# A change to a kernel

A Trainium2 kernel in Tile for eight cores. Each change is traced through the code before it is run; then its result is given, and at the end why.

## The inputs

From the reference program:

~~~python
kernel_name = 'mk_decoder_postln_d1_seqx_r8_316893'
~~~

The reference program's inputs, by name, type and shape, before any split over the cores:

~~~text
x: bfloat16 [4, 256, 256]
ctx_1024: bfloat16 [4, 256, 128]
L0_attn_weight_qkv: bfloat16 [768, 256]
L0_attn_weight_out: bfloat16 [256, 256]
L0_xattn_in_proj_w: bfloat16 [256, 128]
L0_xattn_conv_w: bfloat16 [256, 4]
L0_xattn_conv_b: bfloat16 [256]
L0_xattn_x_proj_w: bfloat16 [40, 256]
L0_xattn_dt_proj_w: bfloat16 [256, 8]
L0_xattn_dt_proj_b: bfloat16 [256]
L0_xattn_A_log: bfloat16 [256, 16]
L0_xattn_D: bfloat16 [256]
L0_ffn_w_gate: bfloat16 [1024, 256]
L0_ffn_w_up: bfloat16 [1024, 256]
L0_ffn_w_down: bfloat16 [256, 1024]
~~~

## The kernel

This version passes the check below.

~~~python
import ml_dtypes
import numpy as np
import concourse.bass as bass
import concourse.tile as tile
from concourse import mybir
from concourse.libnrt import (
    PhysicalAddress,
    get_dma_mask_from_physical,
    logical_to_physical_core_id,
)
F32 = mybir.dt.float32
BF = mybir.dt.bfloat16
F16 = mybir.dt.float16
ACTF = mybir.ActivationFunctionType
OP = mybir.AluOpType
AX = mybir.AxisListType
PSUM = bass.MemoryType.PSUM
MAGIC = 1536.0
CUT = (0, 32, 80, 128)
NEG = -1.0e30
def input_shard_spec():
    return {
        "x": (None, "hbm", None),
        "ctx_1024": (("core_a", "core_b"), None, None),
        "L0_xattn_dt_proj_w": ("hbm", None),
        "L0_xattn_dt_proj_b": ("hbm",),
        "L0_xattn_A_log": ("hbm", None),
        "L0_xattn_D": ("hbm",),
        "L0_ffn_w_gate": (("core_a", "core_b", "hbm"), None),
        "L0_ffn_w_up": (("core_a", "core_b", "hbm"), None),
        "L0_ffn_w_down": (None, ("core_a", "core_b", "hbm")),
    }
def _peer(arm, rank):
    base = arm.logical - arm.logical % 8
    phys = logical_to_physical_core_id(base + rank, arm.node_id_4, trn_type="TRN2")
    return PhysicalAddress.from_phys(phys), get_dma_mask_from_physical(arm.pa.phys, phys)
def kernel(tc, ins, outs):
    nc = tc.nc
    out = outs[0]
    pe, act, dve, pool, sp = nc.tensor, nc.scalar, nc.vector, nc.gpsimd, nc.sync
    core = np.arange(8)
    tab = np.zeros((8, 128, 8), np.float32)
    tab[:, :, 0] = (core % 2 == 0)[:, None]
    tab[:, :, 1] = (core % 2 == 1)[:, None]
    for m in range(4):
        tab[:, :, 2 + m] = np.where(m > core // 2, NEG, 0.0)[:, None]
    tabd = nc.inline_tensor(tab, name="core_table")
    p = np.arange(128)[:, None]
    cst = np.zeros((128, 512 + 248), np.float32)
    cst[:, :512] = (np.arange(512)[None, :] // 16) == p % 32
    cst[:, 512:] = (np.arange(248)[None, :] - 120) == p // 16
    rsel = np.arange(2048)[None, :] // 16 == p
    rseld = nc.inline_tensor(rsel.astype(np.float32).astype(ml_dtypes.bfloat16), name="rep_table")
    cstd = nc.inline_tensor(cst.astype(ml_dtypes.bfloat16), name="sel_table")
    with (
        tc.tile_pool(name="sb", bufs=1) as sb,
        tc.tile_pool(name="wk", bufs=5) as wk,
        tc.tile_pool(name="pm", bufs=3, space=PSUM) as pm,
        tc.tile_pool(name="pt", bufs=2, space=PSUM) as pt,
        tc.tile_pool(name="py", bufs=1, space=PSUM) as py,
        tc.manual_schedule(),
    ):
        def S(shape, dt, name):
            return sb.tile(shape, dt, name=name)
        def M(shape, dt):
            return pm.tile(shape, dt, name="m")
        ctx = S([128, 2, 128], BF, "ctx")
        ipw = S([128, 2, 128], BF, "ipw")
        cw = S([128, 2, 4], BF, "cw")
        cb = S([128, 2], BF, "cb")
        xpw = S([40, 256], BF, "xpw")
        dtw = S([128, 8], BF, "dtw")
        dtb = S([128, 1], BF, "dtb")
        alog = S([128, 16], BF, "alog")
        dd = S([128, 1], BF, "dd")
        tabs = S([128, 8], F32, "tabs")
        xt = S([128, 4, 256], BF, "xt")
        xb = S([128, 256], BF, "xb")
        wqkv = S([128, 6, 256], BF, "wqkv")
        wo = S([128, 2, 256], BF, "wo")
        wff = S([128, 3, 256], BF, "wff")
        gath = S([128, 7, 256], BF, "gath")
        wz = S([128, 256], BF, "wz")
        ident = S([128, 128], BF, "ident")
        identf = S([128, 128], F32, "identf")
        id16 = S([128, 128], F16, "id16")
        rfull = S([128, 2048], BF, "rfull")
        consts = S([128, 512 + 248], BF, "consts")
        selw = consts[:, 512:760]
        ones = S([128, 128], F32, "ones")
        onesb = S([128, 248], BF, "onesb")
        mgt = S([128, 1], F32, "mgt")
        ctxT = S([128, 256], BF, "ctxT")
        xin = S([128, 2, 260], BF, "xin")
        epst = S([128, 4], F32, "epst")
        lnep = S([128, 1], F32, "lnep")
        cinv = S([1, 128], F32, "cinv")
        cm = S([128, 128], BF, "cm")
        G = S([128, 2, 2, 128], BF, "G")
        nC = S([128, 2, 256], BF, "nC")
        H = S([128, 2, 128], BF, "H")
        psum_mine = S([2, 4], F32, "psum_mine")
        dAs = [S([128, 2, 256], F32, f"dA{i}") for i in range(3)]
        y = py.tile([128, 512], F32, name="y")
        def warm(n):
            for _ in range(n):
                pe.matmul(y[:, 256:512], lhsT=wz[:, 0:128], rhs=wz[:], start=True, stop=True)
        def idle(n):
            for _ in range(n):
                pe.matmul(y[:, 0:256], lhsT=wz[:, 0:128], rhs=wz[:], start=False, stop=False)
        dve.memset(wz[:], 0.0)
        dve.memset(onesb[:], 1.0)
        dve.memset(gath[:], 0.0)
        dve.memset(epst[:], 1e-5)
        dve.memset(mgt[:], MAGIC)
        dve.memset(lnep[:], float(np.log(1e-5)))
        dve.memset(cinv[:], 1.0 / 262144.0)
        dve.memset(xin[:, :, 0:4], 0.0)
        dve.memset(psum_mine[:], 0.0)
        dve.memset(ones[:], 1.0)
        dve.memset(cm[:], -1.0 / 256.0)
        dve.memset(nC[:], 1.0 / 256.0)
        for t in dAs:
            dve.memset(t[:, :, 0:1], 0.0)
        act.dma_start(out=ipw[:, 0], in_=ins["L0_xattn_in_proj_w"][0:128, :])
        sp.dma_start(out=ctx[:], in_=ins["ctx_1024"][0].rearrange("(a p) d -> p a d", p=128))
        with nc.allow_non_contiguous_dma(reason="tiny per-channel vectors"):
            pool.dma_start(out=cw[:], in_=ins["L0_xattn_conv_w"].rearrange("(a p) k -> p a k", p=128))
            pool.affine_select(
                out=ident[:], in_=onesb[:, 0:128], pattern=[[-1, 128]], compare_op=OP.is_equal,
                fill=0.0, base=0, channel_multiplier=1)
            pool.dma_start(out=cb[:], in_=ins["L0_xattn_conv_b"].rearrange("(a p) -> p a", p=128))
            pool.dma_start(out=dtb[:], in_=ins["L0_xattn_dt_proj_b"].rearrange("(p o) -> p o", o=1))
            pool.dma_start(out=alog[:], in_=ins["L0_xattn_A_log"][:, :])
        for a in range(2):
            dve.tensor_scalar(nC[:, a, a * 128:(a + 1) * 128], ident[:], -1.0, 1.0 / 256.0, op0=OP.mult, op1=OP.add)
        act.preload_act_table_set("silu_and_others")
        apid = act.partition_id()
        act.dma_start(out=tabs[:], in_=tabd[bass.ds(apid, 1), :, :].rearrange("o p k -> (o p) k"))
        act.dma_start(out=xb[:], in_=ins["x"][bass.ds(apid // 2, 1), :, :].rearrange("o p e -> (o p) e"))
        sp.dma_start(out=ipw[:, 1], in_=ins["L0_xattn_in_proj_w"][128:256, :])
        sp.dma_start(out=xpw[:], in_=ins["L0_xattn_x_proj_w"][:, :])
        with nc.allow_non_contiguous_dma(reason="tiny"):
            sp.dma_start(out=dtw[:], in_=ins["L0_xattn_dt_proj_w"][:, :])
        sp.dma_start(out=wff[:, 0, :], in_=ins["L0_ffn_w_gate"][:, :])
        sp.dma_start(out=wff[:, 1, :], in_=ins["L0_ffn_w_up"][:, :])
        sp.dma_start(out=xt[:], in_=ins["x"].rearrange("l p e -> p l e"))
        sp.dma_start(out=wqkv[:], in_=ins["L0_attn_weight_qkv"].rearrange("(a p) e -> p a e", p=128))
        sp.dma_start(out=consts[:], in_=cstd[:])
        expA = S([128, 16], BF, "expA")
        warm(10)
        psum_all = S([2, 8, 4], F32, "psum_all")
        wmine = S([128, 768], BF, "wmine")
        wall = S([128, 8, 768], BF, "wall")
        rx = S([128, 128], BF, "rx")
        x3 = S([128, 256], BF, "x3")
        ysz = S([128, 256], BF, "ysz")
        with tc.collective(
            replica_groups=[list(range(8))],
            shared_outs=[psum_all[:], wall[:], rx[:], gath[:]],
            sems=6,
        ) as cc:
            cbf = S([128, 2], F32, "cbf")
            dtbf = S([128, 1], F32, "dtbf")
            ddf = S([128, 1], F32, "ddf")
            mI = S([128, 2, 128], BF, "mI")
            mD = S([128, 2, 128], BF, "mD")
            sums = S([128, 3], F32, "sums")
            RA = S([128, 512], BF, "RA")
            def ramul(j0, j1):
                pool.tensor_tensor(
                    RA[:, j0 * 128:j1 * 128].rearrange("p (e n) -> p e n", n=16),
                    consts[:, j0 * 128:j1 * 128].rearrange("p (e n) -> p e n", n=16),
                    expA[:].unsqueeze(1).to_broadcast([128, (j1 - j0) * 8, 16]), op=OP.mult)
            dg = S([128, 2, 4, 128], BF, "dg")
            def diag(a, k0, k1, eng):
                n = k1 - k0
                eng.tensor_tensor(
                    dg[:, a, k0:k1],
                    ident[:].unsqueeze(1).to_broadcast([128, n, 128]),
                    cw[:, a, k0:k1].unsqueeze(2).to_broadcast([128, n, 128]),
                    op=OP.mult,
                )
            diag(1, 0, 4, pool)
            pool.dma_start(out=dd[:], in_=ins["L0_xattn_D"].rearrange("(p o) -> p o", o=1))
            pool.tensor_copy(cbf[:], cb[:])
            pool.tensor_copy(dtbf[:], dtb[:])
            pool.tensor_copy(id16[:], ident[:])
            pool.tensor_scalar(identf[:], ident[:], -1.0, None, op0=OP.mult)
            wT = S([128, 2, 768], BF, "wT")
            woT = S([128, 2, 256], BF, "woT")
            xT = S([128, 2, 4, 128], BF, "xT")
            xbT = S([128, 2, 128], BF, "xbT")
            def tx(a, eng):
                m = M([128, 512], BF)
                for l in range(4):
                    pe.transpose(m[:, l * 128:(l + 1) * 128], xt[:, l, a * 128:(a + 1) * 128], ident[:])
                return lambda: eng(xT[:, a].rearrange("p l n -> p (l n)"), m[:])
            def tw(a, eng):
                m = M([128, 512], BF)
                for f in range(4):
                    pe.transpose(m[:, f * 128:(f + 1) * 128], wqkv[:, f, a * 128:(a + 1) * 128], ident[:])
                return lambda: eng(wT[:, a, 0:512], m[:])
            def F(n):
                return pt.tile([128, 2, 256], F32, name=n)
            ta = [F("ra"), F("ru")]
            tb = [F("ra"), F("ru")]
            mc = M([128, 256], BF)
            mp = [M([128, 128], BF), M([128, 128], BF)]
            for a in range(2):
                pe.transpose(mc[:, a * 128:(a + 1) * 128], ctx[:, a, :], ident[:])
            for a in range(2):
                pe.transpose(mp[a][:], ipw[:, a, :], ident[:])
            ipwT = S([128, 256], BF, "ipwT")
            dve.tensor_copy(ctxT[:], mc[:])
            dve.tensor_copy(ipwT[:, 0:128], mp[0][:])
            diag(0, 0, 2, dve)
            dve.tensor_copy(ipwT[:, 128:256], mp[1][:])
            diag(0, 2, 4, dve)
            warm(2)
            pe.matmul(ta[0][:, 0, :], lhsT=ipwT[:, 0:128], rhs=ctxT[:], start=True, stop=True)
            ms = M([128, 512], BF)
            for a in range(2):
                pe.transpose(ms[:, a * 40:(a + 1) * 40], xpw[:, a * 128:(a + 1) * 128], ident[0:40, 0:40])
            pe.transpose(ms[0:8, 128:256], dtw[:], ident[:])
            pe.matmul(ta[1][:, 0, :], lhsT=ipwT[:, 128:256], rhs=ctxT[:], start=True, stop=True)
            aw = S([128, 3, 256], BF, "aw")
            def absw(j):
                act.activation(aw[:, j, :], wff[:, j, :], ACTF.Abs, accum_out=sums[:, j:j + 1])
            act.copy(xin[:, 0, 4:260], ta[0][:, 0, :])
            xpT = S([128, 2, 40], BF, "xpT")
            dtwT = S([8, 128], BF, "dtwT")
            act.copy(xpT[:].rearrange("p a k -> p (a k)"), ms[:, 0:80])
            dve.tensor_copy(dtwT[:], ms[0:8, 128:256])
            dve.tensor_copy(xin[:, 1, 4:260], ta[1][:, 0, :])
            bcw = S([128, 2, 2, 8, 16], BF, "bcw")
            absw(0)
            absw(1)
            for a in range(2):
                dve.tensor_scalar(mI[:, a, :], ident[:], tabs[:, a:a + 1], None, op0=OP.mult)
            for a in range(2):
                dve.tensor_scalar(G[:, a, a, :], ident[:], -1.0 / 256.0, tabs[:, a:a + 1], op0=OP.add, op1=OP.mult)
                dve.tensor_scalar(G[:, a, 1 - a, :], cm[:], tabs[:, a:a + 1], None, op0=OP.mult)
            u = S([128, 2, 256], BF, "u")
            for a in range(2):
                for k in range(4):
                    pe.matmul(tb[a][:, 0, :], lhsT=dg[:, a, k, :], rhs=xin[:, a, 1 + k:257 + k], start=(k == 0), stop=(k == 3))
                act.activation(u[:, a, :], tb[a][:, 0, :], ACTF.Silu, bias=cbf[:, a:a + 1])
            act.preload_act_table_set("natural_log_exp_and_others")
            wc = S([128, 2, 128], BF, "wc")
            mw_ = M([128, 2, 128], F32)
            for b in range(2):
                pe.matmul(mw_[:, b, :], lhsT=xpw[0:8, b * 128:(b + 1) * 128], rhs=dtwT[:], start=True, stop=True)
            dve.tensor_copy(wc[:], mw_[:])
            for a in range(2):
                pool.tensor_copy(
                    bcw[:, a],
                    xpT[:, a, 8:40].rearrange("p (b n) -> p b n", b=2).unsqueeze(2).to_broadcast([128, 2, 8, 16]))
            ex0 = tx(0, dve.tensor_copy)
            pool.dma_start(out=wff[:, 2, :].rearrange("p (a i) -> p a i", a=2), in_=ins["L0_ffn_w_down"].rearrange("(a p) i -> p a i", p=128))
            pool.dma_start(out=rfull[:], in_=rseld[:])
            ex0()
            mdt, mut = F("ra"), F("ru")
            md = mdt[:, 0, :]
            mu = mut[:, 0, :]
            for a in range(2):
                pe.matmul(md, lhsT=wc[:, a, :], rhs=u[:, a, :], start=(a == 0), stop=(a == 1))
            spl = S([128, 256], F32, "spl")
            splb = S([128, 256], BF, "splb")
            dlt = S([128, 256], BF, "dlt")
            mub = S([128, 256], BF, "mub")
            dve.tensor_scalar(spl[:], md, dtbf[:, 0:1], 30.0, op0=OP.add, op1=OP.min)
            act.activation(spl[:], spl[:], ACTF.Exp)
            act.activation(expA[:], alog[:], ACTF.Exp)
            act.activation(splb[:], spl[:], ACTF.Ln, bias=1.0)
            mb = F("ra")
            for j in range(2):
                for a in range(2):
                    pe.matmul(mb[:, j, :], lhsT=bcw[:, a, j].rearrange("p e n -> p (e n)"), rhs=u[:, a, :], start=(a == 0), stop=(a == 1))
            for a in range(2):
                pe.matmul(mu, lhsT=mI[:, a, :], rhs=u[:, a, :], start=(a == 0), stop=(a == 1))
            dve.tensor_scalar(dlt[:], md, dtbf[:, 0:1], None, op0=OP.add)
            mx_ = M([128, 256], BF)
            for a in range(2):
                pe.transpose(mx_[:, a * 128:(a + 1) * 128], xb[:, a * 128:(a + 1) * 128], ident[:])
            dve.tensor_copy(mub[:], mu)
            for a in range(2):
                dve.tensor_scalar(H[:, a, :], mI[:, 1 - a, :], -1.0 / 256.0, None, op0=OP.add)
            ramul(0, 1)
            ramul(2, 4)
            ramul(1, 2)
            et0 = tw(0, dve.tensor_copy)
            et1 = tw(1, act.copy)
            warm(7)
            ddu = S([128, 2, 256], BF, "ddu")
            bc = S([128, 2, 256], BF, "bc")
            dve.tensor_tensor(ddu[:, 0, :], dlt[:], splb[:], op=OP.max)
            act.copy(bc[:], mb[:])
            absw(2)
            dve.tensor_tensor(ddu[:, 1, :], ddu[:, 0, :], mub[:], op=OP.mult)
            et0()
            pool.tensor_copy(ddf[:], dd[:])
            pool.tensor_scalar(mD[:, 1, :], mI[:, 1, :], ddf[:, 0:1], None, op0=OP.mult)
            pool.dma_start(out=wo[:], in_=ins["L0_attn_weight_out"].rearrange("(a p) e -> p a e", p=128))
            reps = {}
            CH = [(0, 1)] + [(2 + 2 * i, 2) for i in range(7)] + [(1, 1)]
            def rep(c):
                t = [F("ra"), F("ru")]
                reps[c] = t
                g0, n = CH[c]
                for k in (1, 0) if c else (0, 1):
                    for i in range(n):
                        g = g0 + i
                        q, j = g // 4, g % 4
                        qs = slice(32 * q, 32 * q + 32)
                        if k and c > 2:
                            pe.matmul(t[k][:, i, :], lhsT=rfull[:, g * 128:(g + 1) * 128], rhs=ddu[:, k, :], start=True, stop=True)
                            continue
                        w = consts if k else RA
                        pe.matmul(t[k][:, i, :], lhsT=w[qs, j * 128:(j + 1) * 128], rhs=ddu[qs, k, :], start=True, stop=True)
            hcs, dBs, hs_, hvs = {}, {}, {}, {}
            def acta(c):
                t = reps[c]
                n = CH[c][1]
                dA = dAs[c % 3]
                act.activation(dA[:, 0:n, 1:256], t[0][:, 0:n, 1:256], ACTF.Exp, scale=-1.0)
            def actr(c):
                n = CH[c][1]
                dr = wk.tile([128, 2, 256], BF, name="dr")
                act.copy(dr[:, 0:n], reps[c][1][:, 0:n])
                hs_[c] = dr
            def dbm(c):
                n = CH[c][1]
                dB = wk.tile([128, 2, 256], BF, name="dB")
                dBs[c] = dB
                src = hs_[c] if c > 0 else reps[c][1]
                dve.tensor_tensor(dB[:, 0:n], src[:, 0:n], bc[:, 0:1, :].to_broadcast([128, n, 256]), op=OP.mult)
            def scan(c, eng):
                dA, dB = dAs[c % 3], dBs[c]
                n = CH[c][1]
                h = wk.tile([128, 2, 256], BF, name="h")
                dve.tensor_tensor_scan(
                    h[:, 0:n].rearrange("p i t -> p (i t)"), dA[:, 0:n].rearrange("p i t -> p (i t)"),
                    dB[:, 0:n].rearrange("p i t -> p (i t)"), 0.0, op0=OP.mult, op1=OP.add)
                hvs[c] = h
                if eng is not None:
                    hcm(c, eng)
            def hcm(c, eng):
                n, h = CH[c][1], hvs[c]
                hc = wk.tile([128, 2, 256], BF, name="hc")
                eng.tensor_tensor(hc[:, 0:n], h[:, 0:n], bc[:, 1:2, :].to_broadcast([128, n, 256]), op=OP.mult)
                hcs[c] = hc
            def ymm(c):
                g0, n = CH[c]
                for i in range(n):
                    g = g0 + i
                    pe.matmul(y[:, 0:256], lhsT=selw[:, 120 - 8 * g:248 - 8 * g], rhs=hcs[c][:, i, :], start=False, stop=(c == 6 and i == 1))
            def tv(eng):
                m = M([128, 2, 256], BF)
                for a in range(2):
                    for f in range(2):
                        pe.transpose(m[:, a, f * 128:(f + 1) * 128], wqkv[:, 4 + f, a * 128:(a + 1) * 128], ident[:])
                return lambda: eng(wT[:, :, 512:768], m[:])
            def two(eng):
                m = M([128, 2, 256], F32)
                for f in range(2):
                    for o in range(2):
                        pe.matmul(m[:, f, :], lhsT=wo[:, o, f * 128:(f + 1) * 128], rhs=nC[:, o, :], start=(o == 0), stop=(o == 1))
                return lambda: eng(woT[:], m[:])
            s = S([128, 4, 16], F32, "s")
            mx = S([128, 16], F32, "mx")
            def score():
                m = M([128, 4, 16], F32)
                pe.matmul(m[:], lhsT=ones[0:1, 0:128], rhs=tabs[0:1, 2:6].unsqueeze(2).to_broadcast([1, 4, 16]), start=True, stop=False)
                for l in range(4):
                    for f in range(2):
                        pe.matmul(m[:, l, f * 8:(f + 1) * 8], lhsT=prod[:, f, l, :], rhs=selw[:, 120:128], start=False, stop=(l == 3 and f == 1))
                return m
            def smax0(m):
                dve.tensor_reduce(mx[:], m[:].rearrange("p m h -> p h m"), axis=AX.X, op=OP.max)
            def smax1(m):
                dve.tensor_tensor(s[:], m[:], mx[:].unsqueeze(1).to_broadcast([128, 4, 16]), op=OP.subtract)
            def sexp():
                act.activation(s[:], s[:], ACTF.Exp)
            def soft0():
                dve.tensor_reduce(mx[:], s[:].rearrange("p m h -> p h m"), axis=AX.X, op=OP.add)
            def soft1():
                dve.reciprocal(mx[:], mx[:])
            def soft2():
                dve.tensor_tensor(s[:], s[:], mx[:].unsqueeze(1).to_broadcast([128, 4, 16]), op=OP.mult)
            pv = S([128, 4, 256], BF, "pv")
            def pvm(l2):
                m = M([128, 2, 256], F32)
                for i in range(2):
                    for a in range(2):
                        pe.matmul(m[:, i, :], lhsT=xT[:, a, l2 * 2 + i, :], rhs=wT[:, a, 512:768], start=(a == 0), stop=(a == 1))
                vb = S([128, 2, 256], BF, f"vb{l2}")
                def ev():
                    act.copy(vb[:], m[:])
                def mul(eng):
                    eng.tensor_tensor(
                        pv[:, 2 * l2:2 * l2 + 2, :].rearrange("p l (h d) -> p (l h) d", d=16),
                        vb[:].rearrange("p l (h d) -> p (l h) d", d=16),
                        s[:, 2 * l2:2 * l2 + 2, :].rearrange("p l h -> p (l h)").unsqueeze(2).to_broadcast([128, 32, 16]), op=OP.mult)
                return ev, mul
            oT = S([128, 2, 128], BF, "oT")
            def otr():
                mo = M([128, 2, 128], F32)
                for f in range(2):
                    for l in range(4):
                        pe.matmul(mo[:, f, :], lhsT=pv[:, l, f * 128:(f + 1) * 128], rhs=ident[:], start=(l == 0), stop=(l == 3))
                act.copy(oT[:], mo[:])
            lns = {}
            x1 = S([128, 256], F32, "x1")
            sz = S([128, 256], F32, "sz")
            hold = {}
            def oproj():
                m = M([128, 256], F32)
                hold["x1p"] = m
                for a in range(2):
                    pe.matmul(m[:], lhsT=xbT[:, a, :], rhs=nC[:, a, :], start=(a == 0), stop=False)
                for f in range(2):
                    pe.matmul(m[:], lhsT=oT[:, f, :], rhs=woT[:, f, :], start=False, stop=(f == 1))
            def x1sz():
                nx = hold["x1p"]
                sq1 = S([128, 256], BF, "sq1")
                ss1 = S([128, 1], F32, "ss1")
                rs = S([128, 1], F32, "rs1")
                act.activation(sq1[:], nx[:], ACTF.Square, accum_out=ss1[:])
                act.activation(rs[:], ss1[:], ACTF.Ln, scale=1.0 / 256.0, bias=epst[:, 0:1])
                act.activation(rs[:], rs[:], ACTF.Exp, scale=-0.5)
                act.activation(sz[:], nx[:], ACTF.Exp, scale=rs[:, 0:1])
                act.activation(x1[:], nx[:], ACTF.Copy, scale=rs[:, 0:1])
                act.activation(sz[:], sz[:], ACTF.Ln, bias=1.0)
                act.activation(sz[:], sz[:], ACTF.Exp, scale=-1.0)
            ws = S([128, 3], F32, "ws")
            rws = S([128, 3], F32, "rws")
            wq = S([128, 3, 256], F16, "wq")
            def wscale():
                cc.wait_inc(cc.sems[0], inc0, acquire=[psum_all[:]])
                mt = M([128, 32], F32)
                pe.matmul(mt[:], lhsT=cinv[:], rhs=psum_all[0:1].rearrange("p r k -> p (r k)"), start=True, stop=True)
                return mt
            def wquant0(j):
                dve.tensor_scalar(wq[:, j, :], wff[:, j, :], rws[:, j:j + 1], MAGIC, op0=OP.mult, op1=OP.add)
            def wquant1():
                dve.tensor_scalar(wq[:], wq[:], MAGIC + 1.0, MAGIC - 1.0, op0=OP.min, op1=OP.max)
            def wtrans():
                m = M([128, 6, 128], F16)
                for j in range(6):
                    pe.transpose(m[:, j, :], wq[:, j // 2, (j % 2) * 128:(j % 2 + 1) * 128], id16[:])
                return m
            def wsend(m):
                act.activation(wmine[:], m[:].rearrange("p j i -> p (j i)"), ACTF.Copy, bias=-MAGIC)
                hold["inc1"] = cc.remote_dma_broadcast_einops(wall[:], wmine[:], remote_sem=cc.sems[1], repeat="R p f -> S p R f")
            ac = act.copy
            rep(0)
            acta(0)
            dbm(0)
            dve.tensor_copy(xbT[:].rearrange("p a n -> p (a n)"), mx_[:, 0:256])
            rep(1)
            warm(2)
            mS = M([2, 4], F32)
            pe.matmul(mS[:, 0:3], lhsT=ones[:, 0:2], rhs=sums[:], start=True, stop=True)
            actr(1)
            acta(1)
            act.activation(psum_mine[:, 0:3], mS[:, 0:3], ACTF.Copy, bias=32768.0e-5)
            inc0 = cc.remote_dma_broadcast_einops(psum_all[:], psum_mine[:], remote_sem=cc.sems[0], repeat="R p f -> S p R f")
            et1()
            ex1 = tx(1, dve.tensor_copy)
            rep(2)
            warm(2)
            scan(0, pool)
            dbm(1)
            ex1()
            qT = S([128, 2, 128], BF, "qT")
            mq = M([128, 2, 128], F32)
            for f in range(2):
                for a in range(2):
                    pe.matmul(mq[:, f, :], lhsT=wT[:, a, f * 128:(f + 1) * 128], rhs=xbT[:, a, :], start=(a == 0), stop=(a == 1))
            actr(2)
            acta(2)
            prod = S([128, 2, 4, 128], BF, "prod")
            def kprod(f):
                m = M([128, 4, 128], F32)
                kb = S([128, 4, 128], BF, f"kb{f}")
                for a in range(2):
                    pe.matmul(m[:].rearrange("p l n -> p (l n)"), lhsT=wT[:, a, 256 + f * 128:384 + f * 128], rhs=xT[:, a].rearrange("p l n -> p (l n)"), start=(a == 0), stop=(a == 1))
                act.copy(kb[:], m[:])
                pool.tensor_tensor(prod[:, f], kb[:], qT[:, f, :].unsqueeze(1).to_broadcast([128, 4, 128]), op=OP.mult)
            scan(1, None)
            dbm(2)
            dve.tensor_scalar(mD[:, 0, :], mI[:, 0, :], ddf[:, 0:1], None, op0=OP.mult)
            act.activation(qT[:], mq[:], ACTF.Copy, scale=0.25)
            kprod(0)
            kprod(1)
            rep(3)
            actr(3)
            acta(3)
            scan(2, None)
            mt = wscale()
            dve.tensor_reduce(ws[:], mt[:].rearrange("p (r k) -> p k r", r=8)[:, 0:3, :], axis=AX.X, op=OP.add)
            dbm(3)
            dve.reciprocal(rws[:], ws[:])
            hcm(1, pool)
            hcm(2, pool)
            e2 = tv(ac)
            e2()
            rep(4)
            for a in range(2):
                pe.matmul(y[:, 0:256], lhsT=mD[:, a, :], rhs=u[:, a, :], start=(a == 0), stop=False)
            rep(5)
            scan(3, None)
            actr(4)
            acta(4)
            actr(5)
            sm = score()
            wquant0(0)
            smax0(sm)
            wquant0(1)
            smax1(sm)
            sexp()
            wquant0(2)
            dbm(4)
            ve0, vm0 = pvm(0)
            ve1, vm1 = pvm(1)
            rep(6)
            ve0()
            ve1()
            acta(5)
            actr(6)
            soft0()
            wquant1()
            soft1()
            soft2()
            mw = wtrans()
            ymm(0)
            vm0(pool)
            vm1(pool)
            scan(4, None)
            hcm(3, pool)
            hcm(4, pool)
            acta(6)
            dbm(5)
            dbm(6)
            wsend(mw)
            rep(7)
            actr(7)
            e1 = two(ac)
            e1()
            rep(8)
            actr(8)
            ymm(1)
            scan(5, pool)
            ymm(2)
            otr()
            dbm(7)
            acta(7)
            acta(8)
            oproj()
            scan(6, pool)
            dbm(8)
            x1sz()
            idle(2)
            ymm(3)
            idle(2)
            ymm(4)
            idle(3)
            ymm(5)
            idle(3)
            scan(7, None)
            scan(8, None)
            hcm(7, dve)
            hcm(8, dve)
            dve.tensor_tensor(sz[:], sz[:], x1[:], op=OP.mult)
            ymm(7)
            ymm(8)
            ymm(6)
            m2 = M([128, 256], F32)
            pe.matmul(m2[:], lhsT=identf[:], rhs=x1[:], start=True, stop=False)
            dve.scalar_tensor_tensor(ysz[:], y[:, 0:256], -1.0, sz[:], op0=OP.mult, op1=OP.mult)
            for t in (m2,):
                for a in range(2):
                    pe.matmul(t[:], lhsT=ysz[:, a * 128:(a + 1) * 128], rhs=G[:, a].rearrange("p k c -> p (k c)"), start=False, stop=False)
            for arm in tc.SwitchCoreId([mybir.EngineType.Pool], n=256):
                r = arm.logical % 8
                pa_, mask = _peer(arm, r ^ 1)
                cc.remote_dma(
                    rx[:], ysz[:, (1 - r % 2) * 128:(2 - r % 2) * 128], remote_sem=cc.sems[2],
                    pid=pa_.pnc, routing_id=pa_.rid, dma_engine_mask=mask)
            cc.wait_inc(cc.sems[2], 16, acquire=[rx[:]])
            for t in (m2,):
                pe.matmul(t[:], lhsT=rx[:], rhs=H[:].rearrange("p k c -> p (k c)"), start=False, stop=True)
            warm(15)
            sq = S([128, 256], BF, "sq")
            ss = S([128, 1], F32, "ss")
            lv2 = S([128, 1], F32, "lv2")
            sd2 = S([128, 1], F32, "sd2")
            rs2 = S([128, 1], F32, "rs2")
            x2 = S([128, 256], F32, "x2")
            dm = S([128, 1], F32, "dm")
            act.activation(sq[:], m2[:], ACTF.Square, accum_out=ss[:])
            dve.tensor_reduce(dm[:], m2[:], axis=AX.X, op=OP.max, apply_absolute_value=True)
            act.activation(lv2[:], ss[:], ACTF.Ln, scale=1.0 / 256.0, bias=epst[:, 0:1])
            act.activation(sd2[:], lv2[:], ACTF.Exp, scale=0.5, bias=lnep[:, 0:1])
            act.activation(rs2[:], lv2[:], ACTF.Exp, scale=-0.5)
            act.preload_act_table_set("silu_and_others")
            xs = S([128, 1], F32, "xs")
            dve.scalar_tensor_tensor(xs[:], dm[:], 1.0 / 127.0, sd2[:], op0=OP.mult, op1=OP.add)
            k1 = S([128, 1], F32, "k1")
            dve.reciprocal(k1[:], xs[:])
            xq = S([128, 256], F16, "xq")
            dve.tensor_scalar(xq[:], m2[:], k1[:, 0:1], MAGIC, op0=OP.mult, op1=OP.add)
            act.activation(x2[:], m2[:], ACTF.Copy, scale=rs2[:, 0:1])
            m = M([128, 256], F16)
            for a in range(2):
                pe.transpose(m[:, a * 128:(a + 1) * 128], xq[:, a * 128:(a + 1) * 128], id16[:])
            sgu = S([128, 2], F32, "sgu")
            dve.tensor_scalar(sgu[:], ws[:, 0:2], xs[:, 0:1], rs2[:, 0:1], op0=OP.mult, op1=OP.mult)
            xqT = S([128, 2, 128], BF, "xqT")
            dve.tensor_scalar(xqT[:].rearrange("p a n -> p (a n)"), m[:], -MAGIC, None, op0=OP.add)
            cc.wait_inc(cc.sems[1], hold["inc1"], acquire=[wall[:]])
            ep = S([128, 1], F32, "ep")
            h1 = S([128, 1028], F32, "h1")
            gs = S([128, 1024], F32, "gs")
            hm = S([128, 2], F32, "hm")
            ts = [[pt.tile([128, 256], F32, name=n) for n in ("ra", "ru")] for c in range(2)] + [[M([128, 256], F32), M([128, 256], F32)]]
            ts.append([pt.tile([128, 256], F32, name=n) for n in ("ra", "ru")])
            def hred(c):
                dve.tensor_reduce(h1[:, 1024:1025], h1[:, c * 256:(c + 1) * 256], axis=AX.X, op=OP.max, apply_absolute_value=True)
            rsg = S([128, 1], F32, "rsg")
            r23 = S([128, 1], F32, "r23")
            dve.reciprocal(rsg[:], sgu[:, 1:2])
            pool.tensor_scalar(ep[:], rsg[:], 1e-5, None, op0=OP.mult)
            pool.tensor_tensor(r23[:], rsg[:], rws[:, 2:3], op=OP.mult)
            def gup(c, w):
                for a in range(2):
                    pe.matmul(ts[c][w][:], lhsT=xqT[:, a, :], rhs=wall[:, 2 * c:2 * c + 2, w * 256 + a * 128:w * 256 + (a + 1) * 128], start=(a == 0), stop=(a == 1))
            def sil(c):
                act.activation(gs[:, c * 256:(c + 1) * 256], ts[c][0][:], ACTF.Silu, scale=sgu[:, 0:1])
            def hmul(c):
                sl = slice(c * 256, (c + 1) * 256)
                dve.tensor_tensor(h1[:, sl], ts[c][1][:], gs[:, sl], op=OP.mult)
            gup(0, 0)
            sil(0)
            gup(0, 1)
            hmul(0)
            hred(0)
            gup(1, 0)
            sil(1)
            gup(2, 0)
            sil(2)
            gup(1, 1)
            hmul(1)
            gup(3, 0)
            sil(3)
            gup(2, 1)
            hmul(2)
            gup(3, 1)
            hmul(3)
            dve.tensor_reduce(hm[:, 0:1], h1[:, 256:1025], axis=AX.X, op=OP.max, apply_absolute_value=True)
            warm(20)
            hs = S([128, 1], F32, "hs")
            dve.scalar_tensor_tensor(hs[:], hm[:, 0:1], 1.0 / 127.0, ep[:], op0=OP.mult, op1=OP.add)
            k2 = S([128, 1], F32, "k2")
            dve.reciprocal(k2[:], hs[:])
            hq = S([128, 1024], F16, "hq")
            hqT = S([128, 8, 128], BF, "hqT")
            dve.tensor_scalar(hq[:, 0:256], h1[:, 0:256], k2[:, 0:1], MAGIC, op0=OP.mult, op1=OP.add)
            rso = S([128, 1], F32, "rso")
            eso = S([128, 1], F32, "eso")
            x2s = S([128, 256], BF, "x2s")
            pool.tensor_tensor(rso[:], k2[:], r23[:], op=OP.mult)
            pool.tensor_scalar(x2s[:], x2[:], rso[:, 0:1], None, op0=OP.mult)
            pool.tensor_scalar(eso[:], rso[:], rso[:, 0:1], 1e-5, op0=OP.mult, op1=OP.mult)
            act.activation(hq[:, 768:1024], h1[:, 768:1024], ACTF.Identity, scale=k2[:, 0:1], bias=mgt[:, 0:1])
            dve.tensor_scalar(hq[:, 256:768], h1[:, 256:768], k2[:, 0:1], MAGIC, op0=OP.mult, op1=OP.add)
            hb = [M([128, 256], F16), M([128, 512], F16), M([128, 256], F16)]
            where = {0: (0, 0), 1: (0, 1), 6: (2, 0), 7: (2, 1)} | {j: (1, j - 2) for j in range(2, 6)}
            for j in (0, 1, 6, 7, 2, 3, 4, 5):
                k, o = where[j]
                pe.transpose(hb[k][:, o * 128:(o + 1) * 128], hq[:, j * 128:(j + 1) * 128], id16[:])
            dve.tensor_scalar(hqT[:, 0:2].rearrange("p j n -> p (j n)"), hb[0][:], -MAGIC, None, op0=OP.add)
            act.activation(hqT[:, 6:8].rearrange("p j n -> p (j n)"), hb[2][:], ACTF.Copy, bias=-MAGIC)
            dve.tensor_scalar(hqT[:, 2:6].rearrange("p j n -> p (j n)"), hb[1][:], -MAGIC, None, op0=OP.add)
            act.preload_act_table_set("natural_log_exp_and_others")
            st3 = S([128, 6], F32, "st3")
            mv3 = S([128, 2], F32, "mv3")
            rs3 = S([128, 1], F32, "rs3")
            m3 = pt.tile([128, 256], F32, name="ra")
            for r in (0, 1, 6, 7, 2, 3, 4, 5):
                pe.matmul(m3[:], lhsT=hqT[:, r, :], rhs=wall[:, r, 512:768], start=(r == 0), stop=(r == 5))
                if r == 7:
                    pe.matmul(m3[:], lhsT=ident[:], rhs=x2s[:], start=False, stop=False)
            dve.bn_stats(st3[:], m3[:])
            dve.bn_aggr(mv3[:], st3[:])
            act.activation(rs3[:], mv3[:, 1:2], ACTF.Ln, bias=eso[:, 0:1])
            act.activation(rs3[:], rs3[:], ACTF.Exp, scale=-0.5)
            dve.tensor_scalar(x3[:], m3[:], mv3[:, 0:1], rs3[:, 0:1], op0=OP.subtract, op1=OP.mult)
            for arm in tc.SwitchCoreId([mybir.EngineType.Pool], n=256):
                r = arm.logical % 8
                if r == 0:
                    for q in range(3):
                        cc.wait_inc(cc.sems[3 + q], 3 * 16 + 4 * 8, acquire=[gath[CUT[q]:CUT[q + 1]]])
                else:
                    pa_, mask = _peer(arm, 0)
                    for q in range(3):
                        cc.remote_dma(
                            gath[CUT[q]:CUT[q + 1], r - 1, :], x3[CUT[q]:CUT[q + 1], :], remote_sem=cc.sems[3 + q],
                            pid=pa_.pnc, routing_id=pa_.rid, dma_engine_mask=mask)
        ov = out[:, :, :].rearrange("b (h p) f -> p (b h) f", p=128)
        act.dma_start(out=ov[:, 0, :], in_=x3[:])
        for q, eng in enumerate((sp, act, sp)):
            eng.dma_start(out=ov[CUT[q]:CUT[q + 1], 1:8, :], in_=gath[CUT[q]:CUT[q + 1]])
~~~

## The check

Each version is built for the chip and then run in the instruction-level simulator with its race detector on. The run must end, and the outputs must be finite and agree with the reference within bounds. A version can fail by a data race, a semaphore race, a deadlock, NaN or inf, wrong values, a read of memory that it has not written, or a refusal by the build. The simulator fills memory that was never written with NaN and refuses most reads of bytes that still belong to an earlier tile. Tile gives a tile its slot at its first write; tiles of one tag take their slots in the order in which the code first writes them, while other ready work may be reordered; a deadlock over slots is found when the kernel is built.

## Change 1, to the kernel above

~~~diff
--- before.py
+++ after.py
@@ -577,9 +577,11 @@
             ymm(8)
             ymm(6)
             m2 = M([128, 256], F32)
-            pe.matmul(m2[:], lhsT=identf[:], rhs=x1[:], start=True, stop=False)
+            m2b = M([128, 256], F32)
+            for t in (m2, m2b):
+                pe.matmul(t[:], lhsT=identf[:], rhs=x1[:], start=True, stop=False)
             dve.scalar_tensor_tensor(ysz[:], y[:, 0:256], -1.0, sz[:], op0=OP.mult, op1=OP.mult)
-            for t in (m2,):
+            for t in (m2, m2b):
                 for a in range(2):
                     pe.matmul(t[:], lhsT=ysz[:, a * 128:(a + 1) * 128], rhs=G[:, a].rearrange("p k c -> p (k c)"), start=False, stop=False)
             for arm in tc.SwitchCoreId([mybir.EngineType.Pool], n=256):
@@ -589,28 +591,26 @@
                     rx[:], ysz[:, (1 - r % 2) * 128:(2 - r % 2) * 128], remote_sem=cc.sems[2],
                     pid=pa_.pnc, routing_id=pa_.rid, dma_engine_mask=mask)
             cc.wait_inc(cc.sems[2], 16, acquire=[rx[:]])
-            for t in (m2,):
+            for t in (m2, m2b):
                 pe.matmul(t[:], lhsT=rx[:], rhs=H[:].rearrange("p k c -> p (k c)"), start=False, stop=True)
             warm(15)
             sq = S([128, 256], BF, "sq")
             ss = S([128, 1], F32, "ss")
-            lv2 = S([128, 1], F32, "lv2")
             sd2 = S([128, 1], F32, "sd2")
             rs2 = S([128, 1], F32, "rs2")
             x2 = S([128, 256], F32, "x2")
             dm = S([128, 1], F32, "dm")
-            act.activation(sq[:], m2[:], ACTF.Square, accum_out=ss[:])
-            dve.tensor_reduce(dm[:], m2[:], axis=AX.X, op=OP.max, apply_absolute_value=True)
-            act.activation(lv2[:], ss[:], ACTF.Ln, scale=1.0 / 256.0, bias=epst[:, 0:1])
-            act.activation(sd2[:], lv2[:], ACTF.Exp, scale=0.5, bias=lnep[:, 0:1])
-            act.activation(rs2[:], lv2[:], ACTF.Exp, scale=-0.5)
+            act.activation(sq[:], m2[:], ACTF.Square, scale=1e-5 / 16.0, accum_out=ss[:])
+            dve.tensor_reduce(dm[:], m2b[:], axis=AX.X, op=OP.max, apply_absolute_value=True)
+            pool.tensor_scalar(sd2[:], ss[:], 1e-15, 0.5, op0=OP.add, op1=OP.pow)
             act.preload_act_table_set("silu_and_others")
             xs = S([128, 1], F32, "xs")
-            dve.scalar_tensor_tensor(xs[:], dm[:], 1.0 / 127.0, sd2[:], op0=OP.mult, op1=OP.add)
+            pool.tensor_scalar(xs[:], dm[:], 1.0 / 127.0, sd2[:, 0:1], op0=OP.mult, op1=OP.add)
             k1 = S([128, 1], F32, "k1")
-            dve.reciprocal(k1[:], xs[:])
+            pool.tensor_scalar(k1[:], xs[:], -1.0, None, op0=OP.pow)
+            pool.tensor_scalar(rs2[:], sd2[:], -1.0, 1e-5, op0=OP.pow, op1=OP.mult)
             xq = S([128, 256], F16, "xq")
-            dve.tensor_scalar(xq[:], m2[:], k1[:, 0:1], MAGIC, op0=OP.mult, op1=OP.add)
+            dve.tensor_scalar(xq[:], m2b[:], k1[:, 0:1], MAGIC, op0=OP.mult, op1=OP.add)
             act.activation(x2[:], m2[:], ACTF.Copy, scale=rs2[:, 0:1])
             m = M([128, 256], F16)
             for a in range(2):
@@ -683,7 +683,6 @@
             dve.tensor_scalar(hqT[:, 0:2].rearrange("p j n -> p (j n)"), hb[0][:], -MAGIC, None, op0=OP.add)
             act.activation(hqT[:, 6:8].rearrange("p j n -> p (j n)"), hb[2][:], ACTF.Copy, bias=-MAGIC)
             dve.tensor_scalar(hqT[:, 2:6].rearrange("p j n -> p (j n)"), hb[1][:], -MAGIC, None, op0=OP.add)
-            act.preload_act_table_set("natural_log_exp_and_others")
             st3 = S([128, 6], F32, "st3")
             mv3 = S([128, 2], F32, "mv3")
             rs3 = S([128, 1], F32, "rs3")
@@ -694,8 +693,7 @@
                     pe.matmul(m3[:], lhsT=ident[:], rhs=x2s[:], start=False, stop=False)
             dve.bn_stats(st3[:], m3[:])
             dve.bn_aggr(mv3[:], st3[:])
-            act.activation(rs3[:], mv3[:, 1:2], ACTF.Ln, bias=eso[:, 0:1])
-            act.activation(rs3[:], rs3[:], ACTF.Exp, scale=-0.5)
+            pool.tensor_scalar(rs3[:], mv3[:, 1:2], eso[:, 0:1], -0.5, op0=OP.add, op1=OP.pow)
             dve.tensor_scalar(x3[:], m3[:], mv3[:, 0:1], rs3[:, 0:1], op0=OP.subtract, op1=OP.mult)
             for arm in tc.SwitchCoreId([mybir.EngineType.Pool], n=256):
                 r = arm.logical % 8
~~~

### Trace

1. The diff, hunk by hunk.
 - First hunk: a new PSUM tile `m2b` under pool `pm`, tag "m" (3 slots). The loops `for t in (m2, m2b)` repeat the opening matmul from `x1` and the two matmuls from `ysz` and `G`.
 - Second hunk, top: the closing matmul from `rx` and `H` also goes to `m2b`.
 - Second hunk, middle: `lv2` and three ScalarE Ln/Exp instructions go. `Square` gains `scale=1e-5 / 16.0`, `dm` reads `m2b`, and `sd2` is made by a Pool add/pow.
 - Second hunk, end: `xs`, `k1` and `rs2` move to Pool, and `xq` reads `m2b`.
 - Third hunk: the second preload of "natural_log_exp_and_others" goes.
 - Fourth hunk: `rs3` becomes one Pool add/pow on `mv3` and `eso`.

2. PSUM space. `pm` has 3 banks, `pt` has two tags ("ra", "ru") of 2 banks each, and `py` has 1. That makes 8 of 8. `m2b` is `[128, 256]` F32, 1024 bytes, padded to one bank, under the existing tag "m", so no bank is added.

3. Could the extra "m" tile close a cycle over slots? The first writes near this place run `mw`, the tile of `two`, `mo`, `x1p`, `m2`, `m2b`, `m`. Call the slots X, Y, Z from `mw`: `two` takes Y, `mo` Z, `x1p` X, `m2` Y, `m2b` Z, `m` X.
 - `m2b` waits for `act.copy(oT[:], mo[:])`, which precedes `oproj` and depends on nothing later.
 - `m` waits for the readers of `x1p`, the last being `act.activation(x1[:], nx[:], ACTF.Copy, scale=rs[:, 0:1])`. The opening matmul on `m2` reads `x1`, so that is already done.

4. The later tiles of the tag. `ts[2][0]`, first written in `gup(2, 0)`, takes Y and needs `m2` read out. Its last reader is `act.activation(x2[:], m2[:], ...)`, ahead of every `sil` on ScalarE. `ts[2][1]`, first written in `gup(2, 1)`, takes Z and needs `m2b` read out by `xq`, which the transposes into `m` already consume. Then `hb[0]` takes X after `xqT`, `hb[2]` takes Y after `sil(2)`, and `hb[1]` takes Z after `hmul(2)`. Those readers precede the `hq` transposes, so every wait points backward.

5. Accumulation flags. Two groups are open at once, one in Y and one in Z. The Trainium skill's PSUM page says a first matmul clears the written bits of its own 2 KiB bank only, on the quadrants it writes. Each target gets, in order, one matmul with `start=True`, two with neither flag, and one with `stop=True`. The start in Z cannot clear bits in Y. `warm(15)` writes bank `y`, whose reader is `ysz`; the `rx` matmul and `warm` come after that in the same places as before. Both tiles therefore hold the same sum.

6. Bank conflicts. `Square` on ScalarE reads `m2` while VectorE's `tensor_reduce` reads `m2b`. These are different banks, as are the pair `x2` (from `m2`) and `xq` (from `m2b`). The last TensorE write to each bank precedes its reads through Tile's tracked dependency. Pool touches no PSUM: `ss`, `dm`, `sd2`, `xs`, `k1`, `rs2`, `mv3`, `eso` and `rs3` all come from `S(...)` in SBUF, apart from pool `sb` having no PSUM space to offer them.

7. Is the arithmetic the same? Before, `sd2` = exp(0.5·ln(ss/256 + 1e-5) + ln 1e-5) = 1e-5·sqrt(ss/256 + 1e-5). Now each element is multiplied by 1e-5/16 before squaring, so `ss` = 1e-10·(Σx²)/256. Adding 1e-15 gives 1e-10·(Σx²/256 + 1e-5), and the power 0.5 gives the same value. `rs2` = 1e-5/`sd2` = (Σx²/256 + 1e-5)^-0.5, as before.

8. Could the small magnitudes underflow? With x near 1, one square is 6.25e-7² ≈ 3.9e-13, and at x = 1e-3 it is about 3.9e-19. Both are normal in fp32 and bf16. `ss` is F32 and near 1e-10, against which 1e-15 stays representable. The base of every power in the second hunk is positive: `ss` + 1e-15, then `sd2` near 1e-5, then `xs`. No NaN or infinity arises here.

9. `xs` = dm/127 + sd2 matches the old expression. `k1` = `xs`^-1 replaces a reciprocal; last-bit differences could flip a rare rounding in `xq`, as any reciprocal change can. `xq` and `sgu` still use the same `k1`, `xs` and `rs2` names, written before their first reads in program order.

10. Who still needs the Ln/Exp tables? After `act.preload_act_table_set("silu_and_others")`, ScalarE runs Copy, Silu, Identity and Copy only. The two last Ln/Exp instructions on `rs3` left together with their preload. `Square` executes before the silu preload with its previous set. `lnep` is still written but unread, and nothing requires a reader. `lv2` has no remaining use.

11. `rs3`: (`mv3` variance + `eso`)^-0.5 equals exp(-0.5·ln(var + eso)). `eso` is written on Pool from `rso` well before, and `mv3` by `bn_aggr`. `eso` = `rso`²·1e-5 is positive and the variance is non-negative, so the base is positive. The output is F32.

12. Operand legality. The pointer-plus-immediate form appears already in `pool.tensor_scalar(eso[:], rso[:], rso[:, 0:1], 1e-5, ...)`. The new piece is `OP.pow` on Pool; the Trainium skill does not say which ALU operators Pool's tensor_scalar accepts. No printed line forbids it. This remains the open risk.

13. Ordering on Pool. The new instructions on `sd2`, `xs`, `k1` and `rs2` stand after the first `SwitchCoreId` and its `wait_inc` on `sems[2]`, and before the wait on `sems[1]`. They need `ss` and `dm`, which need `rx` from the peer; the peer's send also stands earlier in its own Pool stream, so no core waits on a later Pool instruction. `rs3` stands before the last `SwitchCoreId`, whose `remote_dma` reads `x3`, itself dependent on `rs3`. Consecutive dependent Pool instructions stay on the same partitions, and the skill's GPSIMD page assigns each core its own 16; Tile also adds its semaphores. Semaphore counts of the collective are unaltered.

14. Weighing. Slots, banks, formulas, tables and order all hold. The riskiest new access is the read of `m2b` by VectorE beside ScalarE on `m2`; the separate `m2b = M([128, 256], F32)` closes it with its own bank. The remaining doubt is the acceptance of pow on Pool. The forecast is that the version passes.

Verdict before the run: it passes the check (chance of passing: 83 in 100).

### Result

The version was refused by the build.

~~~text
AssertionError: tensor_scalar on nc.gpsimd: op0=add and op1=pow must each be one of bypass, add, subtract, mult, max, min, is_equal, is_gt, is_ge, is_le, is_lt, the Pool engine's TENSOR_SCALAR op set (neuron-cc: NCC_IXCG966 "Instruction engine check failed (Pool)"; a bit-vector op pair is a Vector-engine-only form there, NCC_IBIR766). not_equal and the bit-vector ops run on nc.vector.tensor_scalar; divide, pow, mod and abs_max on neither engine's tensor_scalar
~~~

## Trying a fix

The build stops at `op0=add and op1=pow` on nc.gpsimd, which is the pair in `pool.tensor_scalar(sd2[:], ss[:], 1e-15, 0.5, op0=OP.add, op1=OP.pow)`. Step 12 left pow on Pool as a doubt; the message excludes it from Pool's set and says that neither engine's tensor_scalar has it, so a move to `dve` would not help. The change put the same slip into `k1`, `rs2` and `rs3`. The roots must come from ScalarE's Ln and Exp again. `Square` now leaves `ss` at 1e-10 times the mean square, so Ln takes `scale=1e10` with `epst`, which restores mean + 1e-5. `k1` returns to `dve.reciprocal`. The later Ln/Exp pair for `rs3` gets its table preload back. `m2b`, the scaled `Square` and `xs` on Pool stay.

~~~diff
--- before.py
+++ after.py
@@ -597,4 +597,5 @@
             sq = S([128, 256], BF, "sq")
             ss = S([128, 1], F32, "ss")
+            lv2 = S([128, 1], F32, "lv2")
             sd2 = S([128, 1], F32, "sd2")
             rs2 = S([128, 1], F32, "rs2")
@@ -603,11 +604,12 @@
             act.activation(sq[:], m2[:], ACTF.Square, scale=1e-5 / 16.0, accum_out=ss[:])
             dve.tensor_reduce(dm[:], m2b[:], axis=AX.X, op=OP.max, apply_absolute_value=True)
-            pool.tensor_scalar(sd2[:], ss[:], 1e-15, 0.5, op0=OP.add, op1=OP.pow)
+            act.activation(lv2[:], ss[:], ACTF.Ln, scale=1e10, bias=epst[:, 0:1])
+            act.activation(sd2[:], lv2[:], ACTF.Exp, scale=0.5, bias=lnep[:, 0:1])
+            act.activation(rs2[:], lv2[:], ACTF.Exp, scale=-0.5)
             act.preload_act_table_set("silu_and_others")
             xs = S([128, 1], F32, "xs")
             pool.tensor_scalar(xs[:], dm[:], 1.0 / 127.0, sd2[:, 0:1], op0=OP.mult, op1=OP.add)
             k1 = S([128, 1], F32, "k1")
-            pool.tensor_scalar(k1[:], xs[:], -1.0, None, op0=OP.pow)
-            pool.tensor_scalar(rs2[:], sd2[:], -1.0, 1e-5, op0=OP.pow, op1=OP.mult)
+            dve.reciprocal(k1[:], xs[:])
             xq = S([128, 256], F16, "xq")
             dve.tensor_scalar(xq[:], m2b[:], k1[:, 0:1], MAGIC, op0=OP.mult, op1=OP.add)
@@ -684,4 +686,5 @@
             act.activation(hqT[:, 6:8].rearrange("p j n -> p (j n)"), hb[2][:], ACTF.Copy, bias=-MAGIC)
             dve.tensor_scalar(hqT[:, 2:6].rearrange("p j n -> p (j n)"), hb[1][:], -MAGIC, None, op0=OP.add)
+            act.preload_act_table_set("natural_log_exp_and_others")
             st3 = S([128, 6], F32, "st3")
             mv3 = S([128, 2], F32, "mv3")
@@ -694,5 +697,6 @@
             dve.bn_stats(st3[:], m3[:])
             dve.bn_aggr(mv3[:], st3[:])
-            pool.tensor_scalar(rs3[:], mv3[:, 1:2], eso[:, 0:1], -0.5, op0=OP.add, op1=OP.pow)
+            act.activation(rs3[:], mv3[:, 1:2], ACTF.Ln, bias=eso[:, 0:1])
+            act.activation(rs3[:], rs3[:], ACTF.Exp, scale=-0.5)
             dve.tensor_scalar(x3[:], m3[:], mv3[:, 0:1], rs3[:, 0:1], op0=OP.subtract, op1=OP.mult)
             for arm in tc.SwitchCoreId([mybir.EngineType.Pool], n=256):
~~~

No `OP.pow` remains, and every restored instruction form stood in the passing kernel. With `scale=1e10` the Ln argument is again mean + 1e-5, so `sd2` and `rs2` keep their values. `xs` on Pool uses only mult and add, with a pointer as second scalar, a form that is new there. `lv2` adds 32 bytes per partition, as before the change. The second open group in `m2b` has its own bank; a slot fault hidden by the refusal seems unlikely. Chance of passing: 88 in 100.

The patched version passed the check.

The run confirms that the build accepts the patched version and that its outputs agree; it was not run on a chip, and no hunk was tested alone. The patch cures the fault, for the check. It gives up the Pool roots and the dropped preload. "The roots must come from ScalarE's Ln and Exp again" is too strong: ScalarE also lists `Sqrt`. The quoted pair fits `rs3` as well as `sd2`; the message names no line.

## Why change 1 failed

The rule that decides the case comes from the message: both operators of a Pool `tensor_scalar` have to be in that engine's own set. Before the change these lines were safe because the roots were Ln and Exp activations on ScalarE and `k1` was a `dve.reciprocal`. The `xs` line could stay on Pool, since its two operators are in the set.

On a chip. The build refuses this version, so no program exists and nothing reaches a chip.

The trace in hindsight. Step 12 went wrong. It isolated "The new piece is `OP.pow` on Pool", then let it through on "No printed line forbids it". The `eso` line it cites vouches only for the operand form, a pointer and an immediate; its operators are mult with mult, so nothing printed vouched for `pow`. The code before the change gave a hint, though no proof: its Pool `tensor_scalar` calls use mult alone, and every root or reciprocal goes through Ln/Exp on ScalarE or `dve.reciprocal`. Step 14 named this doubt, yet the trace still gave 83.

Step 13 rested on the `wait_inc` on `sems[2]` and `sems[1]` as places in Pool's stream. By default such a wait executes nothing and holds no engine; later accesses to `rx` and `wall` wait. Step 6 closes with a garbled clause on PSUM space in `sb`; its conclusion, that the Pool operands are in SBUF, stands. In steps 7, 8, 9 and 11 the power instructions were never built; the scaled `Square` of steps 7 and 8 does run in the patched version.

To carry over. When a change moves arithmetic to Pool's `tensor_scalar`, check both operators against that engine's own set: `pow` is in neither Pool's nor the Vector engine's. An operator with no precedent in the passing code is an open question, not yet a fault: `add` had none in a Pool `tensor_scalar` either, and `xs` passed with it. A legal pair such as mult with mult says nothing for it.
